# A change to a kernel

A Trainium2 kernel in raw Bass. Each change is traced through the code before it is run; then its result is given, and at the end why.

## The inputs

The reference program's inputs, by name, type and shape:

~~~text
x: float32 [16, 224, 224, 32]
L0_conv_gamma: float32 [32]
L0_conv_beta: float32 [32]
L0_conv_moving_mean: float32 [32]
L0_conv_moving_var: float32 [32]
L1_conv_R_real: float32 [32, 32, 32, 32]
L1_conv_R_imag: float32 [32, 32, 32, 32]
L1_conv_W: float32 [32, 32]
L1_conv_b: float32 [32]
L2_conv_W: float32 [7, 7, 1, 32]
L2_conv_b: float32 [32]
L3_conv_R_real: float32 [32, 32, 64, 64]
L3_conv_R_imag: float32 [32, 32, 64, 64]
~~~

## The kernel

This version passes the check below. Parts that the changes do not touch are left out, as marked.

~~~python
import numpy as np
import concourse.bass as bass
from concourse import mybir
from contextlib import ExitStack
F32 = mybir.dt.float32
ALU = mybir.AluOpType
ACT = mybir.ActivationFunctionType
AX = mybir.AxisListType
H = 224
W = 224
C = 32
G = 16
T = 2
P = 128
ROW0 = (0, H - P)
ONCE = (slice(0, H // 2), slice(P - H // 2, P))
HALF = W // 2
CG = 4
NCG = C // CG
YQ = 28
# ... lines 21 to 37 stand in the diff
    def done(self, instruction):
        instruction.then_inc(self.sem, 1)
        self.k += 1
    def settle(self):
        self.engine.wait_ge(self.sem, self.base + self.k)
# ... lines 43 to 48 left out
def after(engine, sem, count):
    if not isinstance(count, int) or count > 0:
        engine.wait_ge(sem, count)
class Sample:
    def __init__(self, i, off):
# ... lines 54 to 60 stand in the diff
        self.dev = sb(name + "_dev", [rows, segments, G, 2])
        self.var = sb(name + "_var", [P, G])
# ... lines 63 to 65 left out
        self.ab = sb(name + "_ab", [P, 2, G, 2])
    def hand_over(self, dve, steps, last, sem):
        steps.done(last)
        steps.settle()
        dve.tensor_copy(self.bn[:].rearrange("p s g v -> p (s g v)"),
                        self.rows[:].rearrange("p s g v -> p (s g v)")).then_inc(sem, 1)
    def pe_mean(self, pe, st, once, tile_of, sem):
# ... lines 73 to 76 left out
    def dve_deviations(self, dve, steps, st, sem):
# ... lines 78 to 80 left out
        for s in range(self.segments):
            last = dve.tensor_tensor(self.dev[:, s], self.bn[:, s, :, 1:6:3],
                                     self.gm[0:self.nrows].unsqueeze(2).to_broadcast([self.nrows, G, 2]), ALU.subtract)
        steps.done(last)
        steps.settle()
# ... lines 86 to 95 stand in the diff
                             start=(s == 0), stop=(s == self.segments - 1))
        last.then_inc(sem, 1)
    def dve_variance(self, dve, steps, st, sem):
# ... lines 99 to 101 left out
        dve.tensor_scalar(self.var[:], self.t1[:], GN_EPS, None, ALU.add).then_inc(sem, 1)
    def dve_scales(self, dve, steps):
        newton(dve, steps, self.var[:], self.rs[:], self.t1[:], self.t2[:])
        steps.done(dve.scalar_tensor_tensor(out=self.t2[:], in0=self.gm[:], scalar=-1.0, in1=self.rs[:],
                                            op0=ALU.mult, op1=ALU.mult))
# ... lines 107 to 110 left out
    def row(self, k):
# ... lines 112 to 115 left out
    steps.done(dve.scalar_tensor_tensor(out=t2, in0=t1, scalar=-0.5, in1=v, op0=ALU.mult, op1=ALU.mult))
# ... lines 117 to 123 left out
        last = pe.matmul(st[:, 64 + k:65 + k], rows4[0:1, k, :], one[0:1, 0:1], start=True, stop=True)
    last.then_inc(sem, 1)
class Scope(ExitStack):
# ... lines 127 to 129 left out
    def sb(self, name, shape, dtype=F32):
        return self.enter_context(self.nc.sbuf_tensor(self.prefix + name, shape, dtype))
    def ps(self, name, shape):
        return self.enter_context(self.nc.psum_tensor(self.prefix + name, shape, F32))
    def sem(self, name):
        return self.enter_context(self.nc.semaphore(self.prefix + name))
def pass_fractal(nc, B, d, keep):
    UN = NCG * T
    PAIRS = UN // 2
    SLABS = (1, 2, 1, 1, 2, 1, 1, 2, 1, 2, 1)
    GROUPS = (4, 2, 3, 4, 2, 3, 4, 2, 3, 2, 3)
    with Scope(nc, "a_") as z:
        X = z.sb("X", [P, 2, T, W, C])
        H0 = z.sb("H0", [P, 2, WP, CG])
        Hb = z.sb("H", [P, 2, 3, WP, CG])
# ... lines 145 to 151 left out
        once = z.sb("once", [P, T, P])
        ident = z.sb("ident", [P, P])
# ... lines 154 to 156 left out
        setup = z.sb("setup", [P, 8, C])
# ... lines 158 to 166 left out
        cf = z.sb("cf", [P, 2, 2, C])
# ... lines 168 to 173 left out
        PS = z.ps("PS", [P, 8, 512])
# ... lines 175 to 179 left out
        sem = {n: z.sem(n) for n in names}
        x_in = [[z.sem(f"x_in{k}{t}") for t in range(T)] for k in range(2)]
        x1_stored = [z.sem(f"x1_stored{t}") for t in range(T)]
        block = z.enter_context(nc.Block())
# ... lines 184 to 189 left out
        def looped(engine, body, steps=None, per_turn=0):
# ... lines 191 to 201 left out
        def _(sp):
            for dst, src in ((band, d["band"]), (Fr, d["F1"]), (Dc, d["D1bd"]), (once, d["once1"]),
                             (ident, d["ident"])):
                sp.dma_start(dst[:], src).then_inc(sem["const_in"], 16)
            for k, name in enumerate(("gamma", "beta", "mean", "var")):
                sp.dma_start(par4[:, k, :], d[name].rearrange("(a c) -> a c", a=1).to_broadcast([P, C]))\
                  .then_inc(sem["const_in"], 16)
            def load(s, t):
                sp.dma_start(X[:, s.par, t], d["x"][s.e, ROW0[t]:ROW0[t] + P]).then_inc(x_in[s.par][t], 16)
            def finish(s, following):
                for t in range(T):
                    done = NCG * (t + 1)
# ... lines 214 to 241 left out
            pool.memset(half[:], -0.5).then_inc(sem["setup"], 1)
# ... lines 243 to 247 left out
            pool.wait_ge(sem["setup"], 1)
# ... lines 249 to 262 left out
        def _(act):
            def scale(s, u):
# ... lines 265 to 270 left out
                for k in range(0, CG, 2):
                    c = cg * CG + k
                    last = act.activation(H0[:, u % 2, PAD:PAD + W, k:k + 2], X[:, s.par, t, :, c:c + 2], ACT.Relu,
                                          scale=cf[:, s.par, 0, c:c + 1], bias=cf[:, s.par, 1, c:c + 1])
                last.then_inc(sem["xs_ready"], 1)
            def logs(s, u, j):
# ... lines 277 to 282 left out
                b0 = 2 * (j % 2)
                act.activation(out, PS[:, b0:b0 + 2, 0:2 * W], ACT.Ln, bias=eps[:, 0:1]).then_inc(sem["ln_done"], 1)
            def affine(s, u, k):
# ... lines 286 to 291 left out
                last = act.activation(X1[:, u % 4, :, k], L[:, u % 2, 0, :, k], ACT.Identity,
                                      scale=alp[:, 0, c:c + 1], bias=alp[:, 1, c:c + 1])
# ... lines 294 to 315 left out
                               ACT.Copy).then_inc(sem["zev_done"], 1)
# ... lines 317 to 344 left out
            act.wait_ge(sem["setup"], 2)
# ... lines 346 to 366 left out
                after(pe, sem["zev_done"], U(s, u) - 1)
# ... lines 368 to 374 left out
                after(pe, sem["zev_done"], U(s, 2 * w + 2))
# ... lines 376 to 416 left out
            pe.wait_ge(sem["const_in"], 9 * 16)
            pe.wait_ge(sem["setup"], 1)
            looped(pe, body)
        @block.vector
        def _(dve):
            steps = Steps(dve, sem["dve_step"])
            dve.wait_ge(sem["const_in"], 9 * 16)
            dve.wait_ge(sem["setup"], 1)
# ... lines 425 to 435 left out
            dve.tensor_copy(mv[:, 0], mv[:, 1]).then_inc(sem["setup"], 1)
# ... lines 437 to 459 left out
            def add(s, u):
                t, cg = divmod(u, NCG)
                after(dve, sem["z_ready"], U(s, u) + 1)
                for j in range(2):
                    g = 2 * cg + j
                    mine = X1[:, u % 4, :, 2 * j:2 * j + 2]
                    last = dve.scalar_tensor_tensor(out=mine, in0=mine, scalar=1.0,
                                                    in1=X[:, s.par, t, :, 2 * g:2 * g + 2], op0=ALU.mult, op1=ALU.add,
                                                    accum_out=total[:, s.par, t, g:g + 1])
                last.then_inc(sem["x1_ready"], 1)
# ... lines 470 to 515 left out
            def coefficients(s):
                two = [P, 2, C]
# ... lines 518 to 593 left out
def mix_modes(nc, name, B, pairs, d, spec, out, R, acol, bcol, groups=1):
# ... lines 595 to 599 left out
    with Scope(nc, name) as z:
        Rb = z.sb("R", [P, 2, SC, 64])
# ... lines 602 to 605 left out
        PS = z.ps("PS", [P, 8, 512])
# ... lines 607 to 609 left out
        block = z.enter_context(nc.Block())
# ... lines 611 to 632 left out
        def _(dve):
# ... lines 634 to 638 left out
            def prepare(sc, par, i):
                dve.wait_ge(in_[par], i * (16 + 16 * parts) + (16 + 16 * parts))
                for h in range(2):
# ... lines 642 to 644 left out
                    rows = slice(64 * h, 64 * h + 64)
# ... lines 646 to 705 left out
def pass_spectral(nc, B, d, keep):
    NQ = W // 16
    PAIRS = NQ // 2
# ... lines 709 to 711 left out
    RING = 7
    CHUNKS = C // 4
    with Scope(nc, "c_") as z:
        XC = z.sb("XC", [P, RING, 2, 16 * C])
        XO = z.sb("XO", [P, 2, T, NP, C, NY])
        UT = z.sb("UT", [C, 16, 2, 64])
        V = z.sb("V", [P, 2, HALF, C])
# ... lines 719 to 722 left out
        bias = z.sb("bias", [1, C])
        cst = z.sb("cst", [1, B, C])
# ... lines 725 to 734 stand in the diff
                 "xt_ready", "xt_done", "f_ready", "f_done", "st_in", "st_out", "root_in", "root_out",
                 "dve_step", "stored", "pads")
        sem = {n: z.sem(n) for n in names}
        xin = [z.sem(f"xin{k}") for k in range(RING)]
        block = z.enter_context(nc.Block())
        def turns(engine, body, steps=None, per_turn=0):
# ... lines 741 to 749 left out
            body(None, 0, B - 1, None)
# ... lines 751 to 757 stand in the diff
                sp.dma_start(XC[:, n % RING],
                             d["x1"][e, ROW0[t]:ROW0[t] + P].rearrange("r (h q y) c -> r h q (y c)", h=2, q=PAIRS)[:, :, p])\
                  .then_inc(xin[n % RING], 16)
            def store(e, par, piece):
                t, ph = divmod(piece, NP)
                r0 = PADR + t * (H // 2)
                sp.dma_start(d["x2"][e, r0:r0 + H // 2, ph], XO[ONCE[t], par, t, ph]).then_inc(sem["stored"], 16)
# ... lines 765 to 782 left out
        @block.gpsimd
        def _(pool):
            for h in range(2):
# ... lines 786 to 793 stand in the diff
                                   .rearrange("r (k v) -> (r k) v", k=8), zero[0:8 * n, :]).then_inc(sem["pads"], 16)
# ... lines 795 to 799 left out
            def root(e):
                pool.wait_ge(sem["root_in"], e + 1)
                pool.tensor_tensor(st.rs[:], st.var[:], half[:], ALU.pow).then_inc(sem["root_out"], 1)
# ... lines 803 to 811 left out
        def _(pe):
# ... lines 813 to 815 left out
                after(pe, sem["vev_done"], e * CHUNKS + k)
# ... lines 817 to 829 left out
            def row_sums(e, par, n):
                p, t = divmod(n, T)
                after(pe, sem["f_done"], e * UNITS + (n - 1))
                bank = 2 + 2 * (n % 2)
                for h in range(2):
                    rows = slice(64 * h, 64 * h + 64)
# ... lines 836 to 850 left out
                pe.wait_ge(sem["vev_done"], e * CHUNKS + CHUNKS)
# ... lines 852 to 866 left out
            pe.wait_ge(sem["const_in"], 7 * 16)
# ... lines 868 to 882 left out
                   .then_inc(sem["vev_done"], 1)
# ... lines 884 to 902 left out
        @block.vector
# ... lines 904 to 909 stand in the diff
            steps.settle()
            steps.done(dve.tensor_scalar(cst[:], cst[:], float(W), None, ALU.mult))
            steps.settle()
            def modes(e):
                dve.wait_ge(sem["ys_in"], e * 32 + 32)
                dve.tensor_tensor(UT[0:1, 0, 0, 0:C], UT[0:1, 0, 0, 0:C], cst[:, bass.ds(e, 1), :].squeeze(1),
                                  ALU.add).then_inc(sem["ys_ready"], 1)
            def weights(e, par):
                after(dve, sem["f_ready"], e * UNITS - UNITS)
                dve.tensor_scalar(Ws[:, par], Wbd[:], keep.acol1[:, bass.ds(e, 1)], None, ALU.mult)\
# ... lines 920 to 926 stand in the diff
            def scales(prev):
                dve.wait_ge(sem["st_out"], prev * 2 + 2)
                st.dve_variance(dve, steps, ST, sem["root_in"])
# ... lines 930 to 933 left out
            def body(e, par, prev, nxt):
# ... lines 935 to 942 left out
                for n in range(UNITS):
# ... lines 944 to 946 left out
                    if n == 3 and nxt is not None:
# ... lines 948 to 960 stand in the diff
                        if n == 0:
# ... lines 962 to 974 left out
            weights(0, 0)
# ... lines 976 to 1016 stand in the diff
            body(1, 0, True)
# ... lines 1018 to 1024 left out
            body(None, B - 1, False)
        @block.sync
# ... lines 1027 to 1037 stand in the diff
                if e is None:
                    return
                for cg in range(NCG):
                    sp.wait_ge(sem["x3_ready"], e * C + (cg + 1) * CG)
                    if cg < 4:
                        load(e, cg + 4)
                    elif more:
                        load(e + 1, cg - 4)
# ... lines 1046 to 1062 stand in the diff
            pool.memset(one[:], 1.0)
            pool.memset(N2[:], 0.0).then_inc(sem["setup"], 1)
            pool.wait_ge(sem["setup"], 1)
            with pool.Fori(0, B) as e:
                pool.wait_ge(sem["root_in"], e + 1)
                pool.tensor_tensor(st.rs[:], st.var[:], half[:], ALU.pow).then_inc(sem["root_out"], 1)
        @block.tensor
# ... lines 1070 to 1088 stand in the diff
                if quarter == 0:
                    pe.wait_ge(sem["zev_done"], e * NCG + NCG)
# ... lines 1091 to 1097 left out
            def body(e, prev, more):
                for c in range(C):
                    if prev is None and c in BANDS:
                        pe.wait_ge(bands_in[BANDS.index(c)], 16)
# ... lines 1102 to 1118 left out
            pe.wait_ge(sem["const_in"], NCONST * 16)
            pe.wait_ge(sem["setup"], 1)
            turns(pe, body)
        @block.scalar
        def _(act):
            def reload(e, cg):
                after(act, sem["xp_ready"], e * NCG + (cg - 1))
                for t in range(T):
                    act.dma_start(XR[:, cg % 2, t], d["x3"][e, t * R:t * R + R, cg]).then_inc(x3in[cg % 2], 16)
            def by_channel(e, cg):
                act.wait_ge(x3in[cg % 2], e * 128 + (32 * (cg // 2) + 32))
# ... lines 1130 to 1136 stand in the diff
                    after(act, sem["modes_ready"], e * 4)
# ... lines 1138 to 1144 stand in the diff
                k = quarter % 2
                act.wait_ge(sem["modes_ready"], e * 4 + (quarter + 1))
                after(act, mst[k], e * 32 + 16 * (quarter // 2))
# ... lines 1148 to 1159 stand in the diff
                            by_channel(prev, (c - 4) // 3)
                        if 6 <= c <= 27 and c % 3 == 0:
                            keep_rows_done(prev, (c - 6) // 3)
                        if 5 <= c <= 20 and c % 3 == 2:
# ... lines 1164 to 1177 stand in the diff
        @block.vector
        def _(dve):
# ... lines 1180 to 1209 stand in the diff
                    cg, k = divmod(c, CG)
                    if prev is not None:
                        if 5 <= c <= 26 and c % 3 == 2:
                            statistics(prev, (c - 5) // 3)
                        if c == 28:
                            dve.wait_ge(sem["st_out"], prev * 3 + 1)
                            st.dve_deviations(dve, steps, ST, sem["st_in"])
                        if c == 30:
                            dve.wait_ge(sem["st_out"], prev * 3 + 2)
                            st.dve_variance(dve, steps, ST, sem["root_in"])
                        if c == 31:
                            dve.wait_ge(sem["root_out"], prev + 1)
                            st.dve_scales(dve, steps)
                            for j in range(2):
                                last = dve.tensor_copy(rows4[0:1, j].rearrange("p (q c) -> p q c", c=C),
                                                       st.row(j)[0:1].unsqueeze(1).to_broadcast([1, 4, C]))
                            last.then_inc(sem["st_in"], 1)
# ... lines 1227 to 1262 stand in the diff
        sem = {n: z.sem(n) for n in names}
# ... lines 1264 to 1266 left out
        block = z.enter_context(nc.Block())
# ... lines 1268 to 1287 left out
                sp.dma_start(dst[:], src).then_inc(sem["const_in"], 16)
# ... lines 1289 to 1297 left out
        def _(pe):
            def over_columns(e16, par, cp):
                after(pe, sem["vev_done"], e16 + cp)
# ... lines 1301 to 1307 stand in the diff
            def over_rows(e16, cp):
# ... lines 1309 to 1315 stand in the diff
            def pair(i):
# ... lines 1317 to 1325 left out
            pe.wait_ge(sem["const_in"], 32)
# ... lines 1327 to 1329 left out
        @block.scalar
        def _(act):
            def sample(e):
# ... lines 1333 to 1339 stand in the diff
        @block.vector
        def _(dve):
            def pair(i):
                for par in range(2):
                    e16 = i * 32 + 16 * par
                    after(dve, out_[par], i * (32 * STORES))
                    for cp in range(16):
# ... lines 1347 to 1349 left out
                        dve.wait_ge(sem["f_ready"], e16 + (cp + 1))
                        for t in range(T):
# ... lines 1352 to 1358 stand in the diff
            with dve.Fori(1, B // 2) as i:
                pair(i)
        @block.gpsimd
        def _(pool):
            with pool.Fori(0, B // 2) as i:
                for par in range(2):
                    pool.wait_ge(sem["f_done"], i * 32 + (16 * par + 16))
                    for t in range(T):
                        for y0 in range(0, W, W // STORES):
                            pool.dma_start(d["out"][i * 2 + par, t * R:t * R + R, y0:y0 + W // STORES, :],
                                           OUT[:, par, t, y0:y0 + W // STORES, :]).then_inc(out_[par], 16)
            for par in range(2):
                pool.wait_ge(out_[par], (B // 2) * 32 * STORES)
def tables():
    f = np.float64
    x = np.arange(H)
    rows = np.stack([ROW0[t] + np.arange(P) for t in range(T)])
    counts = np.zeros((T, P))
    for t in range(T):
        counts[t, ONCE[t]] = 1
# ... lines 1379 to 1382 left out
    for name, n in (("1", 32), ("3", 64)):
# ... lines 1384 to 1400 left out
        t["G" + name] = inv.reshape(2 * n, T, -1)
    bd = np.zeros((NYQ, YQ, CG, CG, 32))
    for c in range(CG):
# ... lines 1404 to 1421 stand in the diff
    n = Rr.shape[2]
    m = Rr.shape[3]
    re, im = (np.asarray(r).reshape(C, C, 2, n // 2, m).transpose(2, 1, 3, 4, 0) for r in (Rr, Ri))
# ... lines 1425 to 1430 left out
    pass
# ... lines 1432 to 1438 stand in the diff
        pass_fractal(nc, B, d, keep)
        mix_modes(nc, "b1_", B, 512, d, d["spec1"], d["y1"], d["R1"], keep.acol1, keep.bcol1)
# ... lines 1441 to 1445 left out
def kernel(x, L0_conv_gamma, L0_conv_beta, L0_conv_moving_mean, L0_conv_moving_var, L1_conv_R_real, L1_conv_R_imag,
# ... lines 1447 to 1449 left out
    B = x.shape[0]
    arrays = tables()
# ... lines 1452 to 1458 left out
    wbd = np.zeros((P, P), np.float32)
    for k in range(4):
# ... lines 1461 to 1477 stand in the diff
    for name, a in arrays.items():
# ... lines 1479 to 1486 left out
~~~

## The check

Each version is built for the chip and then run in the instruction-level simulator with its race detector on. The run must end, and the outputs must be finite and agree with the reference within bounds. A version can fail by a data race, a semaphore race, a deadlock, NaN or inf, wrong values, a read of memory that it has not written, or a refusal by the build. The simulator fills memory that was never written with NaN and refuses most reads of bytes that still belong to an earlier tile. The race detector takes semaphore waits and drains, with what follows from them, as order. Queue order serves between TensorE's matmuls and transposes, except in the row-tile case below; on another engine it does not order a compute instruction's write after an earlier compute instruction's read, whatever the distance. It also counts as data races, when nothing orders them, two engines on one PSUM bank and 32-partition quadrant, reads included; two matmuls from different row tiles of one tiling mode into one bank and quadrant; and two Pool instructions in which different Q7 cores both read or both write the same 16 partitions, the cores being counted from each operand's start partition. A wait on an engine's compute instruction covers its earlier compute instructions. Most reads of SBUF or PSUM bytes last written under another tensor's name are refused, padding included.

## Change 1, to the kernel above

~~~diff
--- before.py
+++ after.py
@@ -21,17 +21,21 @@
 NYQ = W // YQ
 GN_EPS = 1e-5
 ROWSTAT = 1.0 / (2 * H)
-NP = 4
-NY = W // NP
-NB = 9
-RB = 26
+NP = 6
+NY = -(-W // NP)
+FULL = W // NP
+TAIL = W % NP
+NB = 15
+RB = 15
 PADR = 3
+HR = RB + 2 * PADR
 ROWS2 = RB * NB + 6
 ROWS3 = RB * NB
 PAD = 8
 WP = 240
 SCALES = (16, 8, 2, 4)
 LEVEL = {2: 0, 4: 1, 8: 2}
+SIGMA2 = 2.25
 class Steps:
     def __init__(self, engine, sem):
         self.engine, self.sem, self.base, self.k = engine, sem, 0, 0
@@ -54,7 +58,8 @@
         self.e, self.par, self.use = i * 2 + off, off % 2, i + off // 2
 class GroupStats:
     def __init__(self, sb, name, segments, count, ahead=False, rows=P):
-        self.segments, self.count, self.nrows = segments, count, rows
+        counts = count if isinstance(count, tuple) else (count,)
+        self.segments, self.counts, self.nrows = segments, counts, rows
         self.bn = sb(name + "_bn", [rows, segments, G, 6])
         self.rows = sb(name + "_rows", [rows, segments, G, 6]) if ahead else self.bn
         self.gm = sb(name + "_gm", [P, G])
@@ -86,10 +91,13 @@
         flat = self.dev[:].rearrange("p s g k -> p (s g k)")
         steps.done(dve.tensor_tensor(flat, flat, flat, ALU.mult))
         steps.settle()
-        pairs = self.dev[:].rearrange("p s g k -> p (s g) k")
-        dve.scalar_tensor_tensor(out=pairs, in0=self.bn[:].rearrange("p s g v -> p (s g) v")[:, :, 2:6:3],
-                                 scalar=1.0 / self.count, in1=pairs, op0=ALU.mult,
-                                 op1=ALU.add).then_inc(sem, 1)
+        each = self.segments // len(self.counts)
+        for k, count in enumerate(self.counts):
+            of = slice(k * each, k * each + each)
+            pairs = self.dev[:, of].rearrange("p s g k -> p (s g) k")
+            last = dve.scalar_tensor_tensor(out=pairs, in0=self.bn[:, of].rearrange("p s g v -> p (s g) v")[:, :, 2:6:3],
+                                            scalar=1.0 / count, in1=pairs, op0=ALU.mult, op1=ALU.add)
+        last.then_inc(sem, 1)
     def pe_variance(self, pe, st, once, tile_of, sem):
         for s in range(self.segments):
             last = pe.matmul(st[:, C:2 * C], once[:, tile_of(s), :], self.dev[:, s],
@@ -725,10 +733,10 @@
         zero = z.sb("zero", [P, NP * C * NY // 8])
         Di = z.sb("Di", [C, W])
         Gr = z.sb("G", [P, T, P])
-        once = z.sb("once", [P, T, P])
+        once = z.sb("once", [P, 2 * T, P])
         ident = z.sb("ident", [P, P])
         half = z.sb("half", [P, G])
-        st = GroupStats(z.sb, "st", T, W)
+        st = GroupStats(z.sb, "st", 2 * T, (NP * FULL, TAIL))
         PS = z.ps("PS", [P, 8, 512])
         ST = PS[:, 6, :]
         names = ("const_in", "setup", "cst_in", "ys_in", "ys_ready", "w_ready", "vps_ready", "vev_done",
@@ -751,7 +759,7 @@
         @block.sync
         def _(sp):
             for dst, src in ((Wbd, d["wbd"]), (WT, d["wt"]), (bias, d["b1"]), (Di, d["Di1"]), (Gr, d["G1"]),
-                             (once, d["once1"]), (ident, d["ident"])):
+                             (once, d["once2"]), (ident, d["ident"])):
                 sp.dma_start(dst[:], src).then_inc(sem["const_in"], 16)
             def load(e, n):
                 p, t = divmod(n, T)
@@ -786,8 +794,10 @@
                 pool.dma_start(UT[:, :, h, :], d["y1"][0, h].rearrange("(a b) v -> b a v", b=C))\
                     .then_inc(sem["ys_in"], 16)
             pool.memset(half[:], -0.5).then_inc(sem["setup"], 1)
+            pool.memset(XO[:].rearrange("p k t h c y -> p (k t) (h c) y")[:, :, TAIL * C:, FULL:], 0.0)\
+                .then_inc(sem["setup"], 1)
             pool.memset(zero[:], 0.0).then_inc(sem["setup"], 1)
-            pool.wait_ge(sem["setup"], 2)
+            pool.wait_ge(sem["setup"], 3)
             for r0, n in ((0, PADR), (PADR + H, ROWS2 - PADR - H)):
                 for e in range(B):
                     pool.dma_start(d["x2"][e, r0:r0 + n].rearrange("r p c y -> r (p c y)")
@@ -904,6 +914,7 @@
         def _(dve):
             steps = Steps(dve, sem["dve_step"])
             dve.wait_ge(sem["const_in"], 7 * 16)
+            dve.wait_ge(sem["setup"], 2)
             dve.wait_ge(sem["cst_in"], 1)
             steps.done(dve.tensor_tensor(cst[:], PS[0:1, 5, 0:B * C].rearrange("p (e c) -> p e c", c=C),
                                          bias[:].unsqueeze(1).to_broadcast([1, B, C]), ALU.add))
@@ -920,7 +931,9 @@
                    .then_inc(sem["w_ready"], 1)
             def statistics(par, i):
                 t, g = divmod(i, G)
-                return dve.bn_stats(st.bn[:, t, g, :], XO[:, par, t, :, 2 * g:2 * g + 2, :].rearrange("p k c y -> p k (c y)"))
+                mine = XO[:, par, t, :, 2 * g:2 * g + 2, :]
+                dve.bn_stats(st.bn[:, t, g, :], mine[:, :, :, 0:FULL])
+                return dve.bn_stats(st.bn[:, T + t, g, :], mine[:, 0:TAIL, :, FULL])
             def deviations(prev):
                 dve.wait_ge(sem["st_out"], prev * 2 + 1)
                 st.dve_deviations(dve, steps, ST, sem["st_in"])
@@ -948,13 +961,13 @@
                         modes(nxt)
                     dve.wait_ge(sem["f_ready"], e * UNITS + (n + 1))
                     for h in range(2):
-                        q = p + PAIRS * h
-                        for ph in range(NP):
+                        y0 = HALF * h + 16 * p
+                        for y in range(y0 // NP, (y0 + 15) // NP + 1):
+                            first, end = max(y0, NP * y), min(y0 + 16, NP * y + NP)
+                            cols = slice((first - y0) * C, (end - y0) * C)
                             last = dve.scalar_tensor_tensor(
-                                out=XO[:, par, t, ph, :, 4 * q:4 * q + 4].rearrange("p c y -> p y c"),
-                                in0=PS[:, 2 + 2 * (n % 2) + h, :].rearrange("p (y k c) -> p k y c", c=C, k=NP)[:, ph],
-                                scalar=0.0,
-                                in1=XC[:, n % RING, h].rearrange("p (y k c) -> p k y c", c=C, k=NP)[:, ph],
+                                out=XO[:, par, t, first - NP * y:end - NP * y, :, y].rearrange("p k c -> p (k c)"),
+                                in0=PS[:, 2 + 2 * (n % 2) + h, cols], scalar=0.0, in1=XC[:, n % RING, h, cols],
                                 op0=ALU.max, op1=ALU.add)
                     last.then_inc(sem["f_done"], 1)
                     if prev is not None:
@@ -976,41 +989,45 @@
             turns(dve, body, steps, per_turn=keep.steps_c)
 def pass_conv(nc, B, d, keep):
     R = H // 2
-    NW = NB * NY
+    BANK = ((0, 8), (8, NB))
+    SPARE = P // 2 - 1
+    HALVES = (slice(0, P // 2), slice(P // 2, P))
+    def first_of(ph):
+        return (P // 2) * (ph // 3) + HR * (ph % 3)
     with Scope(nc, "d_") as z:
-        Bd = z.sb("Bd", [P, C * 3, P])
+        Bd = z.sb("Bd", [P, C * 2, P])
         X2 = z.sb("X2", [P, 4, NB, CG, NY])
-        N2 = z.sb("N2", [P, 4, NB, NY + 2])
-        Rl = z.sb("R", [P, 2, NW])
+        N2 = z.sb("N2", [P, 4, NB, NY + 1])
         X3 = z.sb("X3", [P, 2, NB, CG, NY])
         XR = z.sb("XR", [R, 2, T, NP, CG, NY])
-        XP = z.sb("XP", [R, 2, CG, T, NP, NY])
+        XP = z.sb("XP", [R, 2, CG, T, W])
         Zs = z.sb("Zs", [HALF, 2, P * C])
         SO = z.sb("SO", [P, 2, 512])
         Fr = z.sb("F", [R, T, P])
         Dc = z.sb("D", [HALF, 2, 64])
         rowstat = z.sb("rowstat", [R, 1, P])
-        inside = z.sb("inside", [P, 2])
-        b2 = z.sb("b2", [P, C])
+        inside = z.sb("inside", [P, 4 + NB])
+        ab = z.sb("ab", [P, 2, C])
         cf = z.sb("cf", [P, 3, 2, C])
+        rim = z.sb("rim", [P, C, NB])
         half = z.sb("half", [P, G])
         one = z.sb("one", [1, 1])
         rows4 = z.sb("rows4", [1, 2, P])
         st = GroupStats(z.sb, "st", T, W, rows=R)
         PS = z.ps("PS", [P, 8, 512])
         ST = PS[:, 7, :]
-        names = ("const_in", "setup", "n2_ready", "conv_ready", "relu_ready", "x3_ready", "xp_ready",
+        names = ("const_in", "setup", "cf_ready", "n2_ready", "rim_ready", "conv_ready", "x3_ready", "xp_ready",
                  "bn_read", "zps_ready", "zev_done", "modes_ready", "modes_out", "mst0", "mst1", "st_in", "st_out",
                  "root_in", "root_out", "dve_step")
         sem = {n: z.sem(n) for n in names}
         x2in = [z.sem(f"x2in{k}") for k in range(4)]
         x3in, x3out = ([z.sem(f"{s}{k}") for k in range(2)] for s in ("x3in", "x3out"))
         mst = (sem["mst0"], sem["mst1"])
-        NCONST = 5
+        NCONST = 6
         bands_in = [z.sem(f"bands_in{k}") for k in range(2)]
         BANDS = (0, 12, C)
         row, sample2 = NP * C * NY, ROWS2 * NP * C * NY
-        blocks = bass.AP(d["x2"].tensor, 0, [[sample2, B], [C * NY, NP], [row, 32], [RB * row, NB], [1, C * NY]])
+        blocks = bass.AP(d["x2"].tensor, 0, [[sample2, B], [C * NY, NP], [row, HR], [RB * row, NB], [1, C * NY]])
         block = z.enter_context(nc.Block())
         def turns(engine, body, steps=None, per_turn=0):
             body(0, None, True)
@@ -1027,11 +1044,11 @@
         def _(sp):
             def load(e, cg):
                 for ph in range(NP):
-                    sp.dma_start(X2[32 * ph:32 * ph + 32, cg % 4].rearrange("r b c y -> r b (c y)"),
+                    sp.dma_start(X2[first_of(ph):first_of(ph) + HR, cg % 4].rearrange("r b c y -> r b (c y)"),
                                  blocks[e, ph, :, :, cg * CG * NY:(cg + 1) * CG * NY]).then_inc(x2in[cg % 4], 16)
             def store(e, cg):
                 for ph in range(NP):
-                    rows = slice(32 * ph + PADR, 32 * ph + PADR + RB)
+                    rows = slice(first_of(ph) + PADR, first_of(ph) + PADR + RB)
                     sp.dma_start(d["x3"][e, :, cg, ph].rearrange("(b r) c y -> r b (c y)", r=RB),
                                  X3[rows, cg % 2].rearrange("r b c y -> r b (c y)")).then_inc(x3out[cg % 2], 16)
             def body(e, prev, more):
@@ -1046,17 +1063,18 @@
                     store(e, cg)
             for dst, src in ((Fr, d["F3"]), (Dc, d["D3"]), (rowstat, d["rowstat"]), (inside, d["inside"])):
                 sp.dma_start(dst[:], src).then_inc(sem["const_in"], 16)
-            sp.dma_start(b2[:], d["b2"].rearrange("(a c) -> a c", a=1).to_broadcast([P, C])).then_inc(sem["const_in"], 16)
+            for p in (SPARE, P - 1):
+                sp.dma_start(X2[p:p + 1].rearrange("p k b c y -> p (k b c y)"), d["nil"]).then_inc(sem["const_in"], 16)
             load(0, 0)
             bands = Bd[:].rearrange("p n m -> p (n m)")
             for k in range(2):
-                cols = slice(BANDS[k] * 3 * P, BANDS[k + 1] * 3 * P)
+                cols = slice(BANDS[k] * 2 * P, BANDS[k + 1] * 2 * P)
                 sp.dma_start(bands[:, cols], d["bands"][:, cols]).then_inc(bands_in[k], 16)
             for cg in range(1, 4):
                 load(0, cg)
             turns(sp, body)
             for k in range(2):
-                sp.wait_ge(x3out[k], B * 256)
+                sp.wait_ge(x3out[k], B * (64 * NP))
         @block.gpsimd
         def _(pool):
             pool.memset(half[:], -0.5)
@@ -1070,19 +1088,21 @@
         def _(pe):
             def conv(e, c):
                 pe.wait_ge(sem["n2_ready"], e * C + (c + 1))
-                after(pe, sem["relu_ready"], e * C + (c - 1))
-                for s in range(3):
-                    last = pe.matmul(PS[:, c % 2, 0:NW], Bd[:, c * 3 + s, :], N2[:, c % 4, :, s:s + NY],
-                                     start=(s == 0), stop=(s == 2))
+                pe.wait_ge(sem["rim_ready"], e * C + (c + 1))
+                after(pe, sem["x3_ready"], e * C + (c - 1))
+                for s in range(2):
+                    for k, (b0, b1) in enumerate(BANK):
+                        last = pe.matmul(PS[:, 2 * (c % 2) + k, 0:(b1 - b0) * NY], Bd[:, c * 2 + s, :],
+                                         N2[:, c % 4, b0:b1, s:s + NY], start=(s == 0), stop=(s == 1))
                 last.then_inc(sem["conv_ready"], 1)
             def over_rows(e, cg):
                 pe.wait_ge(sem["xp_ready"], e * NCG + (cg + 1))
-                after(pe, sem["zev_done"], e * NCG + (cg - 1))
+                after(pe, sem["zev_done"], e * NCG + cg)
                 for yc in range(2):
                     for k in range(CG):
                         for t in range(T):
-                            last = pe.matmul(PS[0:HALF, 2 + 2 * (cg % 2) + yc, k * P:k * P + P],
-                                             XP[:, cg % 2, k, t, 2 * yc:2 * yc + 2, :].rearrange("p k y -> p (k y)"),
+                            last = pe.matmul(PS[0:HALF, 4 + yc, k * P:k * P + P],
+                                             XP[:, cg % 2, k, t, HALF * yc:HALF * yc + HALF],
                                              Fr[:, t, :], start=(t == 0), stop=(t == T - 1))
                 last.then_inc(sem["zps_ready"], 1)
             def over_columns(e, quarter):
@@ -1130,7 +1150,10 @@
                 after(act, sem["zps_ready"], e * NCG + (cg - 1))
                 after(act, sem["bn_read"], e * NCG + (cg - 1))
                 for t in range(T):
-                    last = act.activation(XP[:, cg % 2, :, t], XR[:, cg % 2, t].rearrange("p k c y -> p c k y"), ACT.Copy)
+                    whole, end = XP[:, cg % 2, :, t, 0:NP * FULL], XP[:, cg % 2, :, t, NP * FULL:W]
+                    act.activation(whole.rearrange("p c (k y) -> p c k y", k=NP),
+                                   XR[:, cg % 2, t, :, :, 0:FULL].rearrange("p k c y -> p c k y"), ACT.Copy)
+                    last = act.activation(end, XR[:, cg % 2, t, 0:TAIL, :, FULL].rearrange("p k c -> p c k"), ACT.Copy)
                 last.then_inc(sem["xp_ready"], 1)
             def keep_rows_done(e, cg):
                 if cg == 0:
@@ -1138,7 +1161,7 @@
                 act.wait_ge(sem["zps_ready"], e * NCG + (cg + 1))
                 for yc in range(2):
                     last = act.activation(Zs[:, yc].rearrange("p (q c) -> p c q", c=C)[:, CG * cg:CG * cg + CG, :],
-                                          PS[0:HALF, 2 + 2 * (cg % 2) + yc, :].rearrange("p (c q) -> p c q", c=CG),
+                                          PS[0:HALF, 4 + yc, :].rearrange("p (c q) -> p c q", c=CG),
                                           ACT.Copy)
                 last.then_inc(sem["zev_done"], 1)
             def keep_modes(e, quarter):
@@ -1148,12 +1171,28 @@
                 act.activation(SO[:, k, :], PS[:, 6, :], ACT.Copy).then_inc(sem["modes_out"], 1)
                 act.wait_ge(sem["modes_out"], e * 4 + (quarter + 1))
                 act.dma_start(d["spec3"][e, :, quarter * 512:quarter * 512 + 512], SO[:, k, :]).then_inc(mst[k], 16)
+            def norm(e, c):
+                cg, k = divmod(c, CG)
+                if c == 0:
+                    after(act, sem["cf_ready"], e + 1)
+                if k == 0:
+                    act.wait_ge(x2in[cg % 4], e * (32 * NP) + 16 * NP * (cg // 4 + 1))
+                after(act, sem["conv_ready"], e * C + (c - 3))
+                for v, b0, b1 in ((1, 0, 1), (2, NB - 1, NB), (0, 1, NB - 1)):
+                    last = act.activation(N2[:, c % 4, b0:b1, 1:1 + FULL], X2[:, cg % 4, b0:b1, k, 0:FULL], ACT.Identity,
+                                          scale=cf[:, v, 0, c:c + 1], bias=cf[:, v, 1, c:c + 1])
+                last.then_inc(sem["n2_ready"], 1)
             def body(e, prev, more):
                 for c in range(C):
+                    if e is not None:
+                        if c + 2 < C:
+                            norm(e, c + 2)
+                        elif more:
+                            norm(e + 1, c + 2 - C)
                     if prev is not None:
                         if c == 1:
                             for k in range(2):
-                                act.wait_ge(x3out[k], prev * 256 + 256)
+                                act.wait_ge(x3out[k], prev * (64 * NP) + 64 * NP)
                             reload(prev, 0)
                             reload(prev, 1)
                         if 4 <= c <= 25 and c % 3 == 1:
@@ -1164,14 +1203,12 @@
                             reload(prev, (c - 5) // 3 + 2)
                         if c >= 29:
                             keep_modes(prev, c - 29)
-                    if e is not None:
-                        act.wait_ge(sem["conv_ready"], e * C + (c + 1))
-                        after(act, sem["x3_ready"], e * C + (c - 1))
-                        act.activation(Rl[:, c % 2], PS[:, c % 2, 0:NW], ACT.Relu, scale=2.25,
-                                       bias=b2[:, c:c + 1]).then_inc(sem["relu_ready"], 1)
                 if prev is not None:
                     keep_modes(prev, 3)
-            act.wait_ge(sem["setup"], 2)
+            act.wait_ge(sem["setup"], 1)
+            act.wait_ge(sem["const_in"], NCONST * 16)
+            norm(0, 0)
+            norm(0, 1)
             turns(act, body)
             for k in range(2):
                 act.wait_ge(mst[k], B * 32)
@@ -1180,30 +1217,48 @@
             steps = Steps(dve, sem["dve_step"])
             dve.wait_ge(sem["const_in"], NCONST * 16)
             dve.wait_ge(sem["setup"], 1)
-            dve.tensor_scalar(b2[:], b2[:], 2.25, None, ALU.mult).then_inc(sem["setup"], 1)
+            steps.done(dve.memset(X3[HALVES[1]].rearrange("p k b c y -> p (k b c) y")[:, :, FULL:], 0.0))
+            steps.settle()
             def factors(e):
-                steps.done(dve.tensor_copy(cf[:, 0].rearrange("p k c -> p (k c)"),
+                steps.done(dve.tensor_copy(ab[:].rearrange("p k c -> p (k c)"),
                                            keep.ab2[:, bass.ds(e, 1), :].squeeze(1)))
                 steps.settle()
-                for k in range(2):
-                    last = dve.tensor_scalar(cf[:, 1 + k], cf[:, 0], inside[:, k:k + 1], None, ALU.mult)
-                steps.done(last)
+                steps.done(dve.tensor_tensor(rim[:], ab[:, 1].unsqueeze(2).to_broadcast([P, C, NB]),
+                                             inside[:, 4:4 + NB].unsqueeze(1).to_broadcast([P, C, NB]), ALU.mult))
+                for v in range(3):
+                    dve.tensor_scalar(cf[:, v, 0], ab[:, 0], inside[:, v:v + 1], None, ALU.mult)
+                    last = dve.tensor_scalar(cf[:, v, 1], ab[:, 1], inside[:, v:v + 1], inside[:, 3:4], ALU.mult, ALU.add)
+                last.then_inc(sem["cf_ready"], 1)
                 steps.settle()
-            def norm(e, c):
+                steps.done(dve.tensor_scalar(rim[:], rim[:], inside[:, 3:4], None, ALU.add))
+                steps.settle()
+                after(dve, sem["cf_ready"], e + 1)
+            def norm_rim(e, c):
                 cg, k = divmod(c, CG)
                 if k == 0:
-                    dve.wait_ge(x2in[cg % 4], e * 128 + (64 * (cg // 4) + 64))
+                    dve.wait_ge(x2in[cg % 4], e * (32 * NP) + 16 * NP * (cg // 4 + 1))
                 after(dve, sem["conv_ready"], e * C + (c - 3))
-                for v, b0, b1 in ((1, 0, 1), (2, NB - 1, NB), (0, 1, NB - 1)):
-                    last = dve.tensor_scalar(N2[:, c % 4, b0:b1, 1:1 + NY], X2[:, cg % 4, b0:b1, k, :],
-                                             cf[:, v, 0, c:c + 1], cf[:, v, 1, c:c + 1], ALU.mult, ALU.add)
-                last.then_inc(sem["n2_ready"], 1)
+                dve.scalar_tensor_tensor(out=N2[:, c % 4, :, 1 + FULL], in0=X2[:, cg % 4, :, k, FULL],
+                                         scalar=cf[:, 0, 0, c:c + 1], in1=rim[:, c, :], op0=ALU.mult,
+                                         op1=ALU.add).then_inc(sem["rim_ready"], 1)
+            def add(e, c):
+                cg, k = divmod(c, CG)
+                if k == 0:
+                    after(dve, x3out[cg % 2], e * (64 * NP) + (16 * NP) * (cg // 2))
+                dve.wait_ge(sem["conv_ready"], e * C + (c + 1))
+                for h, rows in enumerate(HALVES):
+                    for bank, (b0, b1) in enumerate(BANK):
+                        conv = PS[rows, 2 * (c % 2) + bank, 0:(b1 - b0) * NY].rearrange("p (b y) -> p b y", y=NY)
+                        last = dve.scalar_tensor_tensor(out=X3[rows, cg % 2, b0:b1, k, 0:NY - h], in0=conv[:, :, h:],
+                                                        scalar=0.0, in1=X2[rows, cg % 4, b0:b1, k, 0:NY - h],
+                                                        op0=ALU.max, op1=ALU.add)
+                last.then_inc(sem["x3_ready"], 1)
             def statistics(e, cg):
                 dve.wait_ge(sem["xp_ready"], e * NCG + (cg + 1))
                 for j in range(CG // 2):
                     for t in range(T):
                         last = dve.bn_stats(st.rows[:, t, cg * CG // 2 + j, :],
-                                            XP[:, cg % 2, 2 * j:2 * j + 2, t].rearrange("p c k y -> p c (k y)"))
+                                            XP[:, cg % 2, 2 * j:2 * j + 2, t])
                 last.then_inc(sem["bn_read"], 1)
             def body(e, prev, more):
                 for c in range(C):
@@ -1227,36 +1282,33 @@
                     if e is None:
                         continue
                     if c + 2 < C:
-                        norm(e, c + 2)
+                        norm_rim(e, c + 2)
                     elif more:
                         if c + 2 == C:
                             dve.wait_ge(sem["n2_ready"], e * C + C)
                             factors(e + 1)
-                        norm(e + 1, c + 2 - C)
-                    if k == 0:
-                        after(dve, x3out[cg % 2], e * 256 + 64 * (cg // 2))
-                    dve.wait_ge(sem["relu_ready"], e * C + (c + 1))
-                    dve.tensor_tensor(X3[:, cg % 2, :, k, :], Rl[:, c % 2].rearrange("p (b y) -> p b y", y=NY),
-                                      X2[:, cg % 4, :, k, :], ALU.add).then_inc(sem["x3_ready"], 1)
+                        norm_rim(e + 1, c + 2 - C)
+                    add(e, c)
                 if prev is not None:
                     dve.wait_ge(sem["st_out"], prev * 3 + 3)
                     steps.done(dve.tensor_copy(keep.acol3[:, bass.ds(prev, 1)], ST[:, 64:65]))
                     steps.done(dve.tensor_copy(keep.bcol3[:, bass.ds(prev, 1)], ST[:, 65:66]))
             factors(0)
-            norm(0, 0)
-            norm(0, 1)
+            norm_rim(0, 0)
+            norm_rim(0, 1)
             turns(dve, body, steps, per_turn=keep.steps_d)
 def pass_inverse(nc, B, d, keep):
     R = H // 2
     LG = 8
     NLG = C // LG
     STORES = 4
+    WY = NP * NY
     with Scope(nc, "e_") as z:
         X3 = z.sb("X3", [R, NLG, T, LG // CG, NP, CG, NY])
-        OUT = z.sb("OUT", [R, 2, T, W, C])
+        OUT = z.sb("OUT", [R, 2, T, WY, C])
         UT = z.sb("UT", [P, 2, 32, 2, 32])
-        V = z.sb("V", [P, 4, 2, W])
-        Di = z.sb("Di", [P, W])
+        V = z.sb("V", [P, 4, 2, WY])
+        Di = z.sb("Di", [P, WY])
         Gr = z.sb("G", [P, T, R])
         PS = z.ps("PS", [P, 8, 512])
         names = ("const_in", "vps_ready", "vev_done", "f_ready", "f_done", "out0", "out1")
@@ -1301,7 +1353,7 @@
                 for two in range(2):
                     for k in range(2):
                         half = slice(64 * k, 64 * k + 64)
-                        last = pe.matmul(PS[:, 2 * two + k, 0:W],
+                        last = pe.matmul(PS[:, 2 * two + k, 0:WY],
                                          UT[half, par].rearrange("b a h (q c) -> b (a h q) c", c=C // 2)[:, :, cp + two],
                                          Di[half, :], start=True, stop=True)
                 last.then_inc(sem["vps_ready"], 2)
@@ -1309,7 +1361,7 @@
                 pe.wait_ge(sem["vev_done"], e16 + (cp + 1))
                 after(pe, sem["f_done"], e16 + (cp - 1))
                 for t in range(T):
-                    last = pe.matmul(PS[0:R, 4 + 2 * (cp % 2) + t, 0:2 * W], Gr[:, t, :],
+                    last = pe.matmul(PS[0:R, 4 + 2 * (cp % 2) + t, 0:2 * WY], Gr[:, t, :],
                                      V[:, cp % 4].rearrange("p k y -> p (k y)"),
                                      start=True, stop=True)
                 last.then_inc(sem["f_ready"], 1)
@@ -1333,7 +1385,7 @@
                 for cp in range(16):
                     act.wait_ge(sem["vps_ready"], e * 16 + (cp + 1))
                     after(act, sem["f_ready"], e * 16 + (cp - 3))
-                    act.activation(V[:, cp % 4], PS[:, 2 * (cp % 2):2 * (cp % 2) + 2, 0:W], ACT.Copy).then_inc(sem["vev_done"], 1)
+                    act.activation(V[:, cp % 4], PS[:, 2 * (cp % 2):2 * (cp % 2) + 2, 0:WY], ACT.Copy).then_inc(sem["vev_done"], 1)
             sample(0)
             with act.Fori(1, B) as e:
                 sample(e)
@@ -1352,7 +1404,7 @@
                             for c in range(2):
                                 last = dve.tensor_tensor(
                                     OUT[:, par, t, :, 2 * cp + c].rearrange("p (y k) -> p k y", k=NP),
-                                    PS[0:R, 4 + 2 * (cp % 2) + t, c * W:c * W + W].rearrange("p (k y) -> p k y", k=NP),
+                                    PS[0:R, 4 + 2 * (cp % 2) + t, c * WY:c * WY + WY].rearrange("p (k y) -> p k y", k=NP),
                                     X3[:, lg, t, k // 2, :, 2 * (k % 2) + c, :], ALU.add)
                         last.then_inc(sem["f_done"], 1)
             pair(0)
@@ -1404,18 +1456,29 @@
         bd[:, :, c, c, :] = t["Di1"].T.reshape(NYQ, YQ, 32)
     t["D1bd"] = bd.reshape(NYQ, YQ * CG, CG * 32).transpose(1, 0, 2)
     del t["D1"]
-    by_phase = np.arange(W).reshape(NY, NP).T.reshape(-1)
+    by_phase = np.concatenate([np.arange(NP * FULL).reshape(FULL, NP).T.reshape(-1), np.arange(NP * FULL, W)])
     t["D3"] = t["Di3"].T[by_phase].reshape(2, HALF, 64).transpose(1, 0, 2)
-    t["Di3"] = t["Di3"][:, by_phase]
+    padded = np.concatenate([t["Di3"], np.zeros((64, NP * NY - W))], 1)
+    t["Di3"] = padded.reshape(64, NY, NP).transpose(0, 2, 1).reshape(64, NP * NY)
     t["Di3"] = np.concatenate([t["Di3"]] * 2, 0)
     t["G1"] = np.concatenate([t["G1"]] * 2, 0)
     t["F3"] = t["F3all"]
     del t["F3all"]
-    block = np.arange(NB)[None, :] * RB - PADR + np.tile(np.arange(32), NP)[:, None]
-    t["inside"] = ((block >= 0) & (block < H))[:, [0, NB - 1]]
+    row = np.full(P, -H)
+    phase = np.full(P, NP)
+    for ph in range(NP):
+        first = (P // 2) * (ph // 3) + HR * (ph % 3)
+        row[first:first + HR], phase[first:first + HR] = np.arange(HR), ph
+    block = np.arange(NB)[None, :] * RB - PADR + row[:, None]
+    rows_in = (block >= 0) & (block < H)
+    spare = np.arange(P) == P // 2 - 1
+    t["inside"] = SIGMA2 * np.concatenate([(phase < NP)[:, None], rows_in[:, [0, NB - 1]], spare[:, None],
+                                           rows_in & (phase < TAIL)[:, None]], 1)
+    t["nil"] = np.zeros((1, 4 * NB * CG * NY))
     t["rowstat"] = np.full((H // 2, 1, P), ROWSTAT)
     once = np.broadcast_to(counts.T[:, :, None] * ROWSTAT, (P, T, P))
     t["once1"] = once
+    t["once2"] = np.concatenate([once * (NP * FULL / W), once * (TAIL / W)], 1)
     t["ident"] = np.eye(P)
     return {key: np.ascontiguousarray(v, dtype=np.float32) for key, v in t.items()}
 def mixing(Rr, Ri):
@@ -1432,7 +1495,7 @@
 def program(nc, B, d):
     with Scope(nc, "k_") as z:
         keep = Keep()
-        keep.steps_a, keep.steps_c, keep.steps_d = 228, 11, 14
+        keep.steps_a, keep.steps_c, keep.steps_d = 228, 11, 15
         keep.acol1, keep.bcol1 = z.sb("acol1", [P, B]), z.sb("bcol1", [P, B])
         keep.acol3, keep.bcol3 = z.sb("acol3", [P, B]), z.sb("bcol3", [P, B])
         keep.ab2 = z.sb("ab2", [P, B, 2 * C])
@@ -1461,17 +1524,19 @@
         wbd[k * C:k * C + C, k * C:k * C + C] = wt
     arrays["wbd"] = wbd
     arrays["b1"] = np.asarray(L1_conv_b).reshape(1, C)
-    arrays["b2"] = np.asarray(L2_conv_b)
     w2 = np.asarray(L2_conv_W)[:, :, 0, :]
-    bands = np.zeros((NP, 32, C, 3, NP, 32), np.float32)
-    for dx in range(7):
-        m = np.arange(3, 3 + RB)
-        for pin in range(NP):
-            for pout in range(NP):
-                for s in range(3):
-                    dy = 4 * (s - 1) + pin - pout + 3
+    bands = np.zeros((P, C, 2, P), np.float32)
+    m = np.arange(PADR, PADR + RB)
+    for pin in range(NP):
+        rows_in = (P // 2) * (pin // 3) + HR * (pin % 3) + m
+        for pout in range(NP):
+            rows_out = (P // 2) * (pout // 3) + HR * (pout % 3) + m
+            for s in range(2):
+                dy = NP * (s - 1) + pin - (pout - NP * (pout // 3)) + 3
+                for dx in range(7):
                     if 0 <= dy < 7:
-                        bands[pin, m + dx - 3, :, s, pout, m] = w2[dx, dy][None]
+                        bands[rows_in + dx - 3, :, s, rows_out] = w2[dx, dy][None]
+            bands[P // 2 - 1, :, 1, rows_out] = np.asarray(L2_conv_b)[None]
     arrays["bands"] = bands.reshape(P, -1)
     nc = bacc.Bacc("TRN2", target_bir_lowering=False, num_devices=1, dynamic_dma_scratch_size=4096)
     d = {}
~~~

### Trace

1. Hunks in order.
- Constants: NP=6, NY=38, FULL=37, TAIL=2, NB=15, RB=15, HR=21, ROWS2=231, ROWS3=225.
- GroupStats: a tuple of counts; the variance combine runs per count.
- pass_spectral: `once` has 2T tiles, `st` has 4 segments, a Pool memset covers the XO tail, setup goes from 2 to 3, statistics are split, and the relu-add is cut by column group.
- pass_conv: Bd has 2 shifts; N2 is 39 wide; Rl and b2 go; `ab`, `rim` and `cf_ready`/`rim_ready` come; norm moves to ACT; the add reads PSUM; conv uses banks 0-3 and over_rows banks 4-5.
- pass_inverse: width WY=228.
- Tables and bands are rebuilt; steps_d goes from 14 to 15.

2. Are the split statistics weighted rightly? The first bn_stats sees [P,6,2,37], 444 values, so 222 per even/odd half. The second sees [P,2,2], 2 per half. Counts are (NP*FULL, TAIL) = (222, 2), `each` = 2, so segments 0-1 divide by 222 and 2-3 by 2. Segments `t` and `T + t` match `once2`, scaled by 222/224 and 2/224. The call passing `tile_of` is left out. 444 elements with three free dimensions is within a three-dimensional pattern. The two in-place combines touch disjoint segments after a settle; `last` covers both.

3. XO writes. p=0, h=0: y0=0, y=0..2, the last piece being 12..16, phases 0:4 at column 2. A middle trip, p=3, h=1: y0=160, y=26..29, first piece 160..162 = phases 4:6. Last, p=6, h=1: y0=208, y=34..37, last piece 222..224 = phases 0:2, column 37. `p k c -> p (k c)` merges, since the k step is 32 times NY. PS and XC both hold (y c) in natural order.

4. Who writes column 37 of phases 2..5? The Pool memset with `[:, :, TAIL * C:, FULL:]`, for both parities and both t. It makes the second increment; DVE waits `setup` 2 before any XO write, so a store ordered behind f_done sees it. Pool itself waits 3 before the zero DMAs. The lower pad is 231-227 = 4 rows, 32 partitions of 912 elements, which is `zero`'s width. Waits on `stored` lie in omitted lines.

5. x2 blocks: the last row is 14*15+20=230, inside 231. Bases are 0, 21, 42, 64, 85, 106, leaving partitions 63 and 127. Who writes those in X2? The two `nil` DMAs of 4*15*4*38 elements. Fr, Dc, rowstat, inside and two nils make NCONST=6, and ACT and DVE both wait 96.

6. Semaphore amounts. A load adds 96 and each slot gets two per sample: 192 = 32*NP. For cg=0 the wait is 96, for cg=4 it is 192. x3out gains 4*96=384=64*NP per sample per parity; at cg=6, `add` waits 288 past the base, three stores. A reload of an X2 slot waits x3_ready, which follows conv_ready, which follows both n2_ready and rim_ready, so ACT's and DVE's reads are all behind it.

7. Convolution algebra. Column j of N2 holds q=j-1. For pout<3, shift s gives 6(s-1)+pin-pout, as in dy. For pout≥3 the output in column j is q=j-1, and dy becomes 6s+pin-pout+3, which agrees; `conv[:, :, h:]` drops j=0 and fills X3 0:37. Column 37 of the upper half is memset through `X3[HALVES[1]]`. Row indices run base+0..base+20. The two separated advanced indices yield (15, C), which `[None]` broadcasts.

8. Bias: at partition 63 `inside[:, 0]` is 0 because phase=NP, rows_in is false, and spare gives 2.25. So N2[63] is 2.25 in columns 1..37 and, through rim, in 38. The weight sits only at s=1, whose columns 1..38 are all set. Result 2.25*(conv+b), as the old relu scale made. For phase 2 at q=37, X2 and rim are both 0. Its output is finite and lands at y=224, which is neither in XP nor stored in `out`.

9. Does `factors(e + 1)` overwrite rim or cf while they are read? ACT's reads: DVE waits `n2_ready` e*C+C. DVE's own norm_rim(e,31) was issued at c=29, and queue order does not cover a write after a read. The copy into `ab` is followed by `steps.settle()`, a wait on a later DVE instruction that covers norm_rim; rim and cf are written only afterwards. The reads of `ab` are closed by rim's settle and by `after(dve, sem["cf_ready"], e + 1)`. The in-place rim update stands behind a settle as well. Three dones replace two: 15.

10. N2 slot reuse: both writers wait conv_ready c-3, meaning conv c-4 is finished; they write bytes 1..37 and 38 apart. Column 0 stays from the Pool memset, awaited by both. PE waits for both counters.

11. PSUM: conv c=0 uses banks 0,1 with 304 and 266 columns; c=1 uses 2,3; c=2 waits x3_ready 1. Each bank has its own start, so no group clears another's bits, as the Trainium skill's "PSUM — Partial Sum Buffer" requires. over_rows reuses 4,5 after zev_done cg; ACT's keep of cg-1 is at c=3+3cg, before by_channel(cg) at 4+3cg, so no cycle arises. The upper-half DVE operands all start at partition 64.

12. Deadlock at the turn? ACT c=29 issues norm 31, then keep_modes 0. At c=30 norm(e+1,0) waits cf_ready, needing DVE c=30, which needs n2 32 (given at c=29), conv 30 and st_out prev*3+2. PE's place for the variance is left out. ACT holds only keep_modes 1 behind this wait, so a cycle would need PE to put quarter 2 ahead of the variance. The last trips are guarded by `more`.

13. XP: phases 0..5 by 37, then 222 and 223; `by_phase` has the same order. Splitting `0:NP * FULL` into (k y) gives [R,4,6,37] on both sides. Di3 is padded to 228 and made phase-major; 2*228=456 fits a bank. pass_inverse's printed buffers total 58368+116736+16384+7296+912+896=200592 bytes, well below 208 KiB; the small keep tensors come on top. pass_conv shrinks in Bd and loses Rl.

14. Weighing: no printed line gives a fault. Doubt rests in omitted lines (`tile_of`, store counts, PE's order at c=28..31). The riskiest new access is DVE's rewrite of `rim` and `cf` at c=30, closed by the n2_ready wait and the settle after the `ab` copy. The forecast is that the version passes.

Verdict before the run: it passes the check (chance of passing: 82 in 100).

### Result

The version passed the check. It also gave the right result on a Trainium2 chip.

## Why change 1 passed

A near version read memory that it had not written, or went out of bounds:

~~~text
RuntimeError: Attempt to read data for sbuf tensor d_Bd (id: 81) accessed memory that's potentially conflicting with
  - c_XC (line 139, 
~~~

From that version to this one:

~~~diff
--- before.py
+++ after.py
@@ -1069,5 +1069,5 @@
             bands = Bd[:].rearrange("p n m -> p (n m)")
             for k in range(2):
-                cols = slice(BANDS[k] * 3 * P, BANDS[k + 1] * 2 * P)
+                cols = slice(BANDS[k] * 2 * P, BANDS[k + 1] * 2 * P)
                 sp.dma_start(bands[:, cols], d["bands"][:, cols]).then_inc(bands_in[k], 16)
             for cg in range(1, 4):
~~~

`Bd` shrinks from `C * 3` to `C * 2` tiles of 128 columns, so it holds 64 * 128 = 8192 columns and each channel owns 256. It is loaded in two pieces, cut by `BANDS = (0, 12, C)`. Both ends of `cols = slice(BANDS[k] * 2 * P, BANDS[k + 1] * 2 * P)` use the new stride, giving 0:3072 and 3072:8192, which is every column. `conv` waits on `bands_in` at channels 0 and 12 and reads `Bd[:, c * 2 + s, :]`, so each tile is loaded before it is read.

The near version keeps `BANDS[k] * 3 * P` as the start. Piece 0 is unchanged (the start is 0), but piece 1 becomes 4608:8192. Columns 3072 to 4607, the tiles of channels 12 to 17, are never written. The wait on `bands_in[1]` still passes, because the shorter DMA also adds 16. The bytes there still belong to `XC` of `pass_spectral`, which the message names as `c_XC` under a read of `d_Bd`. The likely first bad read is the first matmul of channel 12.

The deciding rule is the check's: most reads of bytes last written under another tensor's name are refused, this matmul's read of `Bd` among them. The message confirms it.

The trace in hindsight. The forecast was right. No single step decided it; the steps on semaphore amounts (6), band algebra (7) and coefficient reuse (9) carried it. The column slices of the `Bd` load, where the near version broke, were never worked out.

Step 12 is false in "ACT holds only keep_modes 1 behind this wait": `norm(e + 1, 1)` and `keep_modes` 2 and 3 are behind it too.

Steps 2, 4 and 12 rested partly on left-out lines (`tile_of`, waits on `stored`, PE's order at the turn). The pass settles these for the simulated run, and the chip run also gave the right result.

To carry over. When the tile count per channel of a constant loaded in pieces changes, compute both ends of every piece, check that together they cover the whole tensor, and remember that a DMA semaphore shows its piece arrived, not that the pieces meet.
